# A change to a kernel

A Trainium2 kernel in raw Bass. Each change is traced through the code before it is run; then its result is given, and at the end why.

## The inputs

From the reference program:

~~~python
kernel_name = 'mk_gnn_preln_d4_gnn_r8_8488b8'
~~~

The reference program's inputs, by name, type and shape:

~~~text
x: float32 [6250, 128]
src: int32 [106250]
dst: int32 [106250]
edge_type_8: int32 [106250]
L0_gnn_Wl1: float32 [128, 128]
L0_gnn_bl1: float32 [128]
L0_gnn_Wr1: float32 [128, 128]
L0_gnn_gamma: float32 [128]
L0_gnn_beta: float32 [128]
L0_gnn_Wl2: float32 [128, 128]
L0_gnn_bl2: float32 [128]
L0_gnn_Wr2: float32 [128, 128]
L1_gnn_bases: float32 [2, 4, 128, 128]
L1_gnn_comp: float32 [2, 9, 4]
L1_gnn_root: float32 [2, 128, 128]
L1_gnn_bias: float32 [2, 128]
L2_gnn_W1: float32 [128, 128]
L2_gnn_b1: float32 [128]
L2_gnn_W2: float32 [128, 128]
L2_gnn_b2: float32 [128]
L2_gnn_gamma: float32 [128]
L2_gnn_beta: float32 [128]
L3_gnn_node_anchor: float32 [5, 128]
L3_gnn_attn_w: float32 [5, 128]
L3_gnn_attn_b: float32 [5]
L3_gnn_edge_anchor: float32 [5, 128]
L3_gnn_edge_w: float32 [5, 256]
L3_gnn_edge_b: float32 [5]
~~~

## The kernel

This version passes the check below. Parts that the changes do not touch are left out, as marked.

~~~python
import concourse.bass as bass
from concourse import mybir
from concourse.alu_op_type import AluOpType as ALU
from contextlib import ExitStack
FP = mybir.dt.float32
I32 = mybir.dt.int32
BF = mybir.dt.bfloat16
U8 = mybir.dt.uint8
U16 = mybir.dt.uint16
F8 = mybir.dt.float8e4
ACT = mybir.ActivationFunctionType
AX = mybir.AxisListType
P = 128
N = 6250
E = 106250
NB = 50
# ... lines 17 to 20 left out
COLS = CHUNKS * P
GT = 4
# ... lines 23 to 32 left out
R = 8
A5 = 5
PARTS = 3
B5 = PARTS * A5
D5 = 16
HALO = 48
# ... lines 39 to 42 left out
DENSE = 13
# ... lines 44 to 53 left out
UB = 5
UW = UB * 2 * A5
def gnn_stack(nc, x, src, dst, edge_type, Wl1, bl1, Wr1, gamma0, beta0, Wl2, bl2, Wr2,
# ... lines 57 to 59 left out
    with ctx:
        def sb(name, cols, dt=FP, parts=P):
            return ctx.enter_context(nc.sbuf_tensor(name, [parts, cols], dt))
        def sem(name):
            return ctx.enter_context(nc.semaphore(name))
# ... lines 65 to 71 left out
        dst_rows = dram("dst_rows", [COLS * P], I32)
        adj = dram("adj", [TRASH + (1 << 17), 1], U8)
        X = sb("X", NB * P)
        HA = sb("HA", 2 * NB * P)
        H, A = HA[:, 0:NB * P], HA[:, NB * P:2 * NB * P]
        O = sb("O", NB * P)
        HT = sb("HT", SRCS * PARTS * P // 2)
        T, tail = HT[:, 0:NB * P], HT[:, NB * P:]
        blocks = lambda t: t[:, 0:NB * P].rearrange("p (b f) -> p b f", f=P)
        by_feature = lambda t: t[:, 0:NB * P].rearrange("p (b f) -> p f b", f=P)
        X3, H3, O3, T3 = blocks(X), blocks(H), blocks(O), blocks(T)
        A3 = blocks(A)
        Hs = HT[:, :].bitcast(BF)
        Hs4 = Hs.rearrange("p (b t f) -> p b t f", t=PARTS, f=P)
        adj_tile = [A[:, 0:SRCS * P].bitcast(F8), H[:, 0:SRCS * P].bitcast(F8)]
        adj_zero = O[:, SRCS * P:NB * P]
# ... lines 88 to 116 left out
        G = [GS[:, g * GT * P:(g + 1) * GT * P] for g in range(4)]
        G3 = [t.rearrange("p (j f) -> p j f", f=P) for t in G]
        S = GS[:, 4 * GT * P:]
        S3 = [S[:, i * GT * 2 * P:(i + 1) * GT * 2 * P].rearrange("p (j d) -> p j d", d=2 * P) for i in range(2)]
        S_pair = [S[:, i * 2 * GT * WINDOW:(i + 1) * 2 * GT * WINDOW].rearrange("p (j d) -> p j d", d=WINDOW) for i in range(2)]
        dst_b = [tail[:, i * GT * P:(i + 1) * GT * P].bitcast(I32) for i in range(2)]
# ... lines 123 to 127 left out
        iota = sb("iota", 2 * P)
# ... lines 129 to 148 left out
        in_st, tT = (G[0], G[1]), (G[2], G[3])
        stat = sb("stat", NB)
        stat2 = sb("stat2", NB)
# ... lines 152 to 155 left out
        ext_i = [O[:, a * CHUNKS * EXT:(a + 1) * CHUNKS * EXT].bitcast(I32) for a in range(3)]
        ext3 = [e.rearrange("t (c j) -> t c j", j=EXT) for e in ext_i]
        by_chunk = lambda t: t.rearrange("t (c j) -> t c j", j=EXT)
        cell_key = by_chunk(O[:, 3 * CHUNKS * EXT:3 * CHUNKS * EXT + CHUNKS * EXT // 2].bitcast(U16))
# ... lines 160 to 170 left out
        w_raw = A[:, 0:5 * P].rearrange("p (w f) -> p w f", f=P)
        root_s = A[:, 640:640 + 2 * P].rearrange("p (l o) -> p l o", l=2)
        diag = A[:, 896:896 + 14 * P].rearrange("p (c t) -> p c t", t=P)
        mix = A[:, 2688:2688 + (R + 1) * P].rearrange("p (r f) -> p r f", f=P)
        blk_t = A[:, 3840:3840 + COLS].bitcast(I32)
        blk_f = A[:, 3840 + COLS:3840 + 2 * COLS]
        tile_lo, tile_hi = A[:, 5632:5640], A[:, 5640:5648]
        dst_i, bits_i, mask_i = (H[:, a * COLS:(a + 1) * COLS].bitcast(I32) for a in range(3))
        tmp_i, tmp_f = H[:, 3 * COLS:4 * COLS].bitcast(I32), H[:, 4 * COLS:5 * COLS]
        flag1 = H[:, 5 * COLS:5 * COLS + 16]
        hi_pair = H[:, 5 * COLS + 16:5 * COLS + 16 + COLS // (2 * GT)]
        block_i = H[:, 5 * COLS + 144:5 * COLS + 144 + COLS // GT].bitcast(I32)
# ... lines 183 to 187 left out
        xw_out = [T[:, i * R * P:(i + 1) * R * P] for i in range(4)]
        rest_relation = G[1][:, 0:GT * R].rearrange("p (j r) -> p j r", r=R)
        rest_sel = G[1][:, GT * R:2 * GT * R].rearrange("p (j r) -> p j r", r=R)
        L16 = 4 * GT
        S_l3 = T[:, 0:L16 * P].bitcast(BF).rearrange("p (j d) -> p j d", d=2 * P)
        PRo = T[:, 4096:4096 + NB * 15].rearrange("p (b a) -> p b a", a=15)
        PT = T[:, 4900:4900 + NB * R].rearrange("p (b a) -> p b a", a=R)
# ... lines 195 to 201 stand in the diff
        Qp3 = Qp.rearrange("p (b a) -> p b a", a=B5)
        Q = A[:, 5260:5260 + NB * A5]
        Q3 = Q.rearrange("p (b a) -> p b a", a=A5)
        of_tiles = lambda at, a: A[:, at:at + L16 * a].rearrange("p (j a) -> p j a", a=a)
        p_rows = [of_tiles(5520 + i * L16 * R, R) for i in range(2)]
        z5, y5, d5 = (of_tiles(5800 + i * L16 * A5, A5) for i in (0, 1, 3))
        m5 = A[:, 6120:6120 + L16]
        r5 = A[:, 6136:6136 + L16]
        b5p = A[:, 6152:6152 + L16 * B5 // 2].bitcast(BF).rearrange("p (j a) -> p j a", a=B5)
        products_p = tail[:, 1152:1152 + LOOKED * 245].rearrange("p (j a d) -> p j a d", d=49, a=A5)
        Pp = tail[:, 1888:1888 + NB * B5 // 2].bitcast(BF)
        Pp_part = [Pp[:, t * NB * A5:(t + 1) * NB * A5] for t in range(PARTS)]
        src_rows = tail[:, 2264:2264 + LOOKED * P // 2].bitcast(BF)
        hi_p = tail[:, 2456:2456 + LOOKED * 49].rearrange("p (j d) -> p j d", d=49)
        iota_b = tail[:, 2604:2604 + P].bitcast(BF)
        n5 = [T[:, 5300 + i * NB * A5:5300 + (i + 1) * NB * A5].rearrange("p (b a) -> p b a", a=A5) for i in range(3)]
        zeros = Wcat[0][:, 0:4 * P]
        anchors = Wcat[1][0:UW, 0:UB * P]
        psum = ctx.enter_context(nc.psum_tensor("psum", [P, 8 * 512], FP))
        bank = [psum[:, i * 512:(i + 1) * 512] for i in range(8)]
        by_dst = psum[:, 0:2 * 512]
        b5 = bank[3][:, 0:L16 * A5].rearrange("p (j a) -> p j a", a=A5)
        looked_p = [bank[7][:, 0:245], bank[7][:, 245:490], bank[6][:, 0:245]]
        iota49 = bank[3][:, L16 * A5:L16 * A5 + 49]
# ... lines 226 to 257 left out
        h_ready = sem("h_ready")
# ... lines 259 to 267 left out
        multiplied_d = sem("multiplied_d")
# ... lines 269 to 278 left out
        anchors_clear = sem("anchors_clear")
# ... lines 280 to 302 left out
        dst_in = [sem(f"dst_in{i}") for i in range(2)]
        oht_abs = sem("oht_abs")
# ... lines 305 to 310 left out
        evac_d = sem("evac_d")
# ... lines 312 to 323 left out
        soft_in = sem("soft_in")
        soft_exp = sem("soft_exp")
        soft_mul = sem("soft_mul")
        lo_abs = sem("lo_abs")
        lo_ready = sem("lo_ready")
        ready5 = sem("ready5")
        parts5 = sem("parts5")
# ... lines 331 to 336 stand in the diff
        rest_staged = sem("rest_staged")
        rest_gathered = [sem(f"rest_gathered{z}") for z in range(7)]
        rest_step = [sem(f"rest_step{z}") for z in range(7)]
        rest_windows = sem("rest_windows")
        rest_summed = sem("rest_summed")
        rest_added = sem("rest_added")
        rest_counted = sem("rest_counted")
# ... lines 344 to 350 left out
        HOP1, PROJ, ANCHOR = range(3)
        BY_DVE, BY_ACT = (PROJ,), (HOP1, ANCHOR)
        TO_SAGE1, TO_SAGE2, TO_GIN = range(3)
        blocks_in = lambda i: {PROJ: 2, ANCHOR: UB}.get(i, 1)
        steps_of = lambda i: NB // blocks_in(i)
        steps_before = lambda i, of=range(3): sum(steps_of(l) for l in of if l < i)
# ... lines 357 to 361 left out
        def in_pairs(eng, body):
            body(0, 0, 0)
            body(1, 1, 0)
            with eng.Fori(1, DENSE // 2) as it:
# ... lines 366 to 368 left out
        def in_fours(eng, body, steps):
# ... lines 370 to 372 left out
            with eng.Fori(1, rounds + 1) as it:
# ... lines 374 to 377 left out
        def turn_before(turn, lag):
            return (turn[0], turn[1] - lag) if turn[1] >= lag else (turn[0] - 1, turn[1] - lag + 4)
        def is_block(b, *these):
            return isinstance(b, int) and b in these
        class Chain:
            def __init__(self, eng, sem):
                self.eng, self.sem, self.n = eng, sem, 0
            def __call__(self, ins):
                self.n += 1
                ins.then_inc(self.sem, 1)
# ... lines 388 to 395 left out
        def _(sp):
# ... lines 397 to 408 left out
            def clear_adjacency(first, last, done):
                for g in range(first, last):
                    group = adj[g << 22:(g + 1) << 22, :].rearrange("(p c) o -> p (c o)", p=P)[:, 0:SRCS * GW]
                    sp.dma_start(group.rearrange("p (a c) -> p a c", c=GW),
                                 adj_zero.bitcast(U8).unsqueeze(1).broadcast_to([P, SRCS, GW])).then_inc(done, 16)
# ... lines 414 to 426 left out
            sp.dma_start(X3[:, 0:48, :], x[0:48 * P, :].rearrange("(b p) f -> p b f", p=P)).then_inc(x_in, 16)
            sp.dma_start(X3[0:LAST, 48, :], x[48 * P:N, :]).then_inc(x_in, 16)
# ... lines 429 to 433 left out
            loads += [(root_s, root.rearrange("l i o -> i l o")),
                      (comp_b[:, :], comp.rearrange("l r n -> (l r n)").partition_broadcast(P)),
                      (W1s[:, :], W1), (W2s[:, :], W2)]
            loads += [(row, v.partition_broadcast(P)) for row, v in (
# ... lines 438 to 447 left out
            sp.dma_start(dst_rows.rearrange("(c t p) -> t c p", p=P, c=CHUNKS), ext3[1][:, :, HALO:HALO + P]).then_inc(dst_out, 16)
            def load_adjacency(q, groups):
                for g in groups:
# ... lines 451 to 454 left out
                    if q == TO_GIN and g == 0:
                        sp.wait_ge(combined, 2 * HOP_BLOCKS)
                    if g == 1:
                        sp.wait_ge(split_done, 5 * (q + 1))
                        sp.wait_ge(table_in, (48, 80, 128)[q])
                    elif q * DENSE + g > 1:
                        sp.wait_ge(multiplied_d, q * DENSE + g - (1 if g else 0))
                    tile = adj_tile[g % 2].bitcast(U8)
                    group = adj[g << 22:(g + 1) << 22, :].rearrange("(p c) o -> p (c o)", p=P)
# ... lines 464 to 470 stand in the diff
                        sp.wait_ge(oht_abs, k + 1)
                        sp.dma_start(dst_b[s][:, :], dst_rows[bass.ds(edge, GT * P)].partition_broadcast(P)).then_inc(dst_in[s], 16)
            def store_h(first, last):
                in_table = h_table.rearrange("(b p) f -> p b f", p=P)
                sp.dma_start(in_table[:, first:last, :], H3[:, first:last, :]).then_inc(table_in, 16)
            def store_normed(v, norm, first):
                sp.wait_ge(h_first, first)
                store_h(0, NORM_DVE // 2)
                sp.wait_ge(h_ready, v)
# ... lines 480 to 487 left out
            sp.wait_ge(h_ready, 2)
# ... lines 489 to 497 left out
            def store_first(b, node, place):
                sp.wait_ge(evac_d, steps_before(HOP1) + b + 3)
# ... lines 500 to 502 left out
            with sp.Fori(0, NB // 4) as it:
# ... lines 504 to 508 left out
            sp.dma_start(xw_rows(1, HOP_BLOCKS * P), xw_out[(NB - 1) % 4].rearrange("p (r f) -> p r f", f=P)).then_inc(pads_stored, 16)
            with sp.Fori(0, HOP_BLOCKS) as b:
                sp.wait_ge(hop_evac_d, b + 2)
                sp.sem_inc(sp_turn, 1)
                sp.wait_ge(hop_evac_a, b + 2)
                sp.dma_start(xw_rows(1, sp.snap(b * P, min_val=0, max_val=(HOP_BLOCKS - 1) * P)),
                             xw_out[0].rearrange("p (r f) -> p r f", f=P)).then_inc(hop_stored, 16)
# ... lines 516 to 521 stand in the diff
            for j in range(UB):
                for i, anchor in enumerate((node_anchor, edge_anchor)):
                    row = (2 * j + i) * A5
                    sp.dma_start(anchors[row:row + A5, j * P:(j + 1) * P], anchor).then_inc(anchors_in, 16)
            group_destinations(GROUPS + 4)
            with if_rest(sp):
                sp.wait_ge(rest_table, 2)
                sp.dma_start(q_table.rearrange("(b p) a -> p b a", p=P), Q3).then_inc(rest_table_in, 16)
            sp.wait_ge(evac_d, steps_before(ANCHOR) + steps_of(ANCHOR) // 2 + 2)
            sp.dma_start(out[0:NB // 2 * P, :].rearrange("(b p) f -> p b f", p=P), X3[:, 0:NB // 2, :]).then_inc(stored, 16)
            sp.wait_ge(evac_d, steps_before(ANCHOR) + steps_of(ANCHOR) + 2)
            sp.dma_start(out[NB // 2 * P:48 * P, :].rearrange("(b p) f -> p b f", p=P), X3[:, NB // 2:48, :]).then_inc(stored, 16)
            sp.dma_start(out[48 * P:N, :], X3[0:LAST, 48, :]).then_inc(stored, 16)
            sp.wait_ge(stored, 48)
        @block.gpsimd
        def _(pool):
            nc.gpsimd.iota(iota[:, :], [[1, 2 * P]], base=0, channel_multiplier=0,
                           allow_small_or_imprecise_dtypes=True).then_inc(consts, 1)
            nc.gpsimd.iota(iota_p[:, :], [[0, 1]], base=0, channel_multiplier=1,
                           allow_small_or_imprecise_dtypes=True).then_inc(consts, 1)
            nc.gpsimd.iota(trash_i, [[1, COLS]], base=0, channel_multiplier=1 << 10,
                           allow_small_or_imprecise_dtypes=True).then_inc(consts, 1)
            def gather(to, table, idx, done):
                nc.gpsimd.indirect_dma_start(out=to, out_offset=None, in_=table,
                                             in_offset=bass.IndirectOffsetOnAxis(ap=idx, axis=0)).then_inc(done, 16)
            def gather_pass(l, table):
                with pool.Fori(0, ITERS // 2) as i2:
# ... lines 549 to 582 left out
            def gather_rest(z, *tables):
                with if_rest(pool):
# ... lines 585 to 588 left out
                    with pool.Fori(0, GROUPS) as k:
# ... lines 590 to 610 left out
            nc.gpsimd.memset(O[:, :], 0.0).then_inc(rest_cleared, 1)
            gather_rest(REST_GIN, (h_table, P))
            pool.wait_ge(table_in, 144)
            with pool.Fori(0, ITERS // 2) as i2:
                for u in range(2):
# ... lines 616 to 619 left out
                    for t in range(LOOKED, L16):
# ... lines 621 to 623 left out
        def _(act):
            def sqrt(to, of, v):
                act.wait_ge(to_root, v)
                nc.scalar.activation(to, of, ACT.Sqrt).then_inc(rooted, 1)
            def stage_columns(l, it, u):
                if not is_block(it, 0, 1):
                    act.wait_ge(windows_summed, GROUPS * l + it * 4)
                nc.scalar.activation(stage16[u][:, :], xw_i[:, bass.ds(it * L16, L16)], ACT.Copy).then_inc(idx_staged, 1)
            def evacuate_next(b):
# ... lines 633 to 635 left out
                nc.scalar.activation(A[:, bass.ds(b * P, P)], bank[4][:, 0:P], ACT.Identity,
                                     bias=hop_bias[:, 1:2]).then_inc(hop_evac_a, 1)
            def stage_pass(l):
# ... lines 639 to 646 left out
                with act.Fori((LAG + 1) // 2, ITERS // 2 - 1) as i2:
# ... lines 648 to 654 left out
            def one_hot_rows(it, g, to, used, used_at, meanwhile=None):
                k = it * 4 + g
                act.wait_ge(dst_in[g % 2], 16 * (it * 2 + g // 2 + 1))
                act.wait_ge(used, used_at)
                nc.scalar.activation(to[0], dst_b[g % 2][:, :], ACT.Abs, bias=neg_row[0][:, bass.ds(k, 1)])
                nc.scalar.activation(to[1], dst_b[g % 2][:, :], ACT.Abs, bias=neg_row[1][:, bass.ds(k, 1)]).then_inc(oht_abs, 1)
                if meanwhile:
                    meanwhile()
                act.wait_ge(oht_abs, k + 3)
                nc.scalar.activation(to[0], to[0], ACT.Relu, bias=1.0, scale=-1.0)
                nc.scalar.activation(to[1], to[1], ACT.Relu, bias=1.0, scale=-1.0).then_inc(oht_ready, 1)
            def block_loop(i, stage_block=None, late=None):
                w = width_in(i)
                parts = UW if i == ANCHOR else P
                steps = steps_of(i)
                def body(b, s, turn):
                    n = steps_before(i) + b
                    if stage_block and is_block(b, 0):
                        act.wait_ge(transposed, n + 2)
                        for first in range(2):
                            stage_block(first, first).then_inc(staged_a, 1)
                    act.wait_ge(transposed, n + 3)
                    act.wait_ge(multiplied, n + 1)
                    if i == HOP1:
                        act.wait_ge(evac_d, n + 1)
                    nc.scalar.activation(tT[s][0:parts, 0:w], bank[6 + s][0:parts, 0:w], ACT.Copy).then_inc(t_copied, 1)
                    if stage_block and not is_block(b, steps - 2, steps - 1):
                        stage_block(b + 2, s).then_inc(staged_a, 1)
                    if late and not is_block(b, 0):
                        late(b - 1, 1 - s, turn_before(turn, 1))
                in_fours(act, body, steps)
                if late:
                    late(steps - 1, (steps - 1) % 2, ((steps - 1) // 4, (steps - 1) % 4))
            def normalise(norm):
                act.wait_ge(scales_ready, norm)
                with act.Fori(0, NORM_ACT_STEPS) as it:
                    for j in range(5):
                        b = it * 5 + NORM_DVE + j
                        last = nc.scalar.activation(H[:, bass.ds(b * P, P)], X[:, bass.ds(b * P, P)], ACT.Relu,
                                                    bias=neg_mean[:, bass.ds(b, 1)], scale=stat2[:, bass.ds(b, 1)])
                    last.then_inc(h_act, 1)
            def stage_h(b, s):
                return nc.scalar.activation(in_st[s][:, 0:P], H[:, bass.ds(b * P, P)], ACT.Copy)
            def split(q):
                def middle(c):
                    act.wait_ge(split_rest, 5 * q + c + 1)
                    at = slice(c * 10, min(SRCS, c * 10 + 10))
                    nc.scalar.activation(Hs4[:, at, 1, :], halves_of[c % 2][:, 0:at.stop - at.start, :], ACT.Copy).then_inc(split_mid, 1)
                for c in range(5):
                    at = slice(c * 10, min(SRCS, c * 10 + 10))
                    nc.scalar.activation(Hs4[:, at, 0, :], H3[:, at, :], ACT.Copy).then_inc(split_high, 1)
                    if c:
                        middle(c - 1)
                middle(4)
            def turn_own(q, roots):
                def norm(g):
                    at = bass.ds(g * 4, blocks_of(g))
                    act.wait_ge(to_root, g + roots + 1)
                    nc.scalar.activation(stat2[:, at], stat[:, at], ACT.Sqrt).then_inc(rooted, 1)
                def body(g, s, pair):
                    w = blocks_of(g) * P
                    act.wait_ge(multiplied_d, q * DENSE + g + 1)
# ... lines 717 to 728 left out
            act.sem_inc(oht_abs, 2)
# ... lines 730 to 739 left out
            sqrt(stat2[:, :], stat[:, :], 1)
            normalise(1)
            act.wait_ge(prep_done, 1)
            act.wait_ge(h_act, NORM_ACT_STEPS)
            act.wait_ge(h_ready, 1)
            split(TO_SAGE1)
            turn_own(TO_SAGE1, 1)
            sqrt(sd[:, :], var[:, :], DENSE + 2)
            act.wait_ge(h_ready, 2)
            split(TO_SAGE2)
            turn_own(TO_SAGE2, DENSE + 2)
            sqrt(stat2[:, :], stat[:, :], 2 * DENSE + 3)
            normalise(2)
            def evacuate(m, s, turn):
                act.wait_ge(multiplied, steps_before(HOP1) + m + 3)
                to = xw_out[turn[1]]
                if not is_block(turn[0], 0):
                    act.wait_ge(xw_stored[turn[1]], 16 * turn[0])
                nc.scalar.activation(to[:, 4 * P:8 * P], bank[3 + 2 * s][:, :], ACT.Copy).then_inc(evac_a, 1)
            act.wait_ge(h_ready, 3)
            act.wait_ge(h_act, NORM_ACT_STEPS * 2)
            block_loop(HOP1, stage_h, evacuate)
            stage_pass(0)
            stage_pass(1)
            sqrt(stat2[:, :], stat[:, :], 2 * DENSE + 4)
            normalise(3)
            act.wait_ge(h_ready, 4)
            act.wait_ge(h_act, NORM_ACT_STEPS * 3)
# ... lines 768 to 779 stand in the diff
            def rows_ahead(it, u, g):
                lo = lo_l3[u][:, g * GT:(g + 1) * GT, :]
                def source_distances():
                    act.wait_ge(scattered, 4 if isinstance(it, int) else it * 4 + g - 3)
                    for j in range(GT):
                        last = nc.scalar.activation(lo[:, j, :], iota[:, 0:P], ACT.Abs,
                                                    bias=neg_lo[:, bass.ds(it * L16 + g * GT + j, 1)])
                    last.then_inc(lo_abs, 1)
                one_hot_rows(it, g, [oht_l3[:, g, h, :] for h in range(2)], q_looked, it * 4 + g + 1,
                             source_distances if g < 2 else None)
                if g < 2:
                    act.wait_ge(lo_abs, it * 2 + g + 1)
                    nc.scalar.activation(lo, lo, ACT.Relu, bias=1.0, scale=-1.0).then_inc(lo_ready, 1)
# ... lines 793 to 804 stand in the diff
                    rows_ahead(it + 1, 1 - u, 0)
                    act.wait_ge(soft_in, it + 2)
                    nc.scalar.activation(y5, z5, ACT.Exp).then_inc(soft_exp, 1)
                    stage_16(it + 2, u)
                    rows_ahead(it + 1, 1 - u, 1)
                    copy_sources(it + 1)
                    for g in range(2, 4):
                        rows_ahead(it + 1, 1 - u, g)
            with if_rest(act):
                with act.Fori(0, GROUPS) as k:
                    act.wait_ge(rest_soft, k + 1)
                    nc.scalar.activation(y5[:, 0:GT, :], z5[:, 0:GT, :], ACT.Exp).then_inc(rest_exp, 1)
            act.wait_ge(u_ready, 1)
            block_loop(ANCHOR, lambda b, s: nc.scalar.activation(in_st[s][:, 0:UW], U[:, bass.ds(b * UW, UW)], ACT.Copy))
        @block.tensor
        def _(pe):
# ... lines 821 to 826 left out
            def count_same(n, first, last, width, ahead, behind, first_step):
                for k in range(1, n + 1):
                    pe.wait_ge(same_ready, first_step + k)
                    e = same[k % 2]
                    for i, lo in enumerate(range(first, last, 4)):
# ... lines 832 to 835 left out
                        done = nc.tensor.matmul(bank[behind + i][:, 0:cols], ident_b[:, :], e[:, lo - first:hi - first, HALO - k:HALO - k + P],
                                                start=(k == 1 and ahead != behind), stop=(k == n))
                    done.then_inc(same_used, 1)
# ... lines 839 to 880 left out
            def first_blocks(k, groups):
                return nc.values_load_multi_w_load_instructions(
                    blk_i[0:1, bass.ds(k, groups)], engines=[mybir.EngineType.PE], min_val=0, max_val=NB - 2)[1]
# ... lines 884 to 896 left out
            def sum_pass(l, of_block):
# ... lines 898 to 912 left out
                with pe.Fori(0, LAG) as it:
                    iteration(it, None)
                with pe.Fori(LAG, ITERS) as it:
# ... lines 916 to 918 left out
            def rest_pass(z):
                with if_rest(pe):
                    if z == REST_SAGE1:
                        pe.sem_inc(dense_steps, 5 * DENSE)
                    with pe.Fori(0, GROUPS) as k:
                        pe.wait_ge(rest_gathered[z], 16 * GT * (k + 1))
                        pe.sem_inc(pe_turn, 1)
                        with pe.Fori(0, WINDOWS) as w:
# ... lines 927 to 937 left out
            def multiply(q, between, after=None):
                def body(g, s, pair):
# ... lines 940 to 957 left out
                    if q != TO_GIN:
# ... lines 959 to 973 left out
                    last.then_inc(multiplied_d, 1)
# ... lines 975 to 989 left out
            def gin():
                def hidden(g, s):
                    w = blocks_of(g) * P
                    pe.wait_ge(agg_copied, TO_GIN * DENSE + g + 2)
                    pe.wait_ge(hidden_a, g)
                    nc.tensor.matmul(bank[4][:, 0:w], W1s[:, :], agg_s[s][:, 0:w], start=True, stop=True).then_inc(hidden_d, 1)
                def products(g, s):
                    pe.wait_ge(hidden_a, g + 1)
                    pe.wait_ge(products_d, TO_GIN * DENSE + g)
# ... lines 999 to 1002 left out
                multiply(TO_GIN, {12: hidden, 30: products})
            def block_loop(i, products, first=None):
                w = width_in(i)
                lag = 2 if first else 1
                def body(b, s, turn):
                    n = steps_before(i) + b
                    if i in BY_DVE:
                        pe.wait_ge(staged_d, steps_before(i, BY_DVE) + b + 1)
                    if i in BY_ACT:
                        pe.wait_ge(staged_a, steps_before(i, BY_ACT) + b + 1)
                    pe.wait_ge(t_copied, n + 1)
                    for c in range(0, w, P):
                        last = nc.tensor.transpose(bank[6 + s][:, c:c + P], in_st[s][:, c:c + P], ident[:, :])
                    last.then_inc(transposed, 1)
                    if first and not is_block(b, 0):
                        early(b - 1, 1 - s)
                    if not is_block(b, *range(lag)):
                        product(b - lag, (s + lag) % 2)
                def early(m, s):
                    pe.wait_ge(t_copied, steps_before(i) + m + 3)
                    first(m, s)
                def product(m, s):
                    if not first:
                        pe.wait_ge(t_copied, steps_before(i) + m + 3)
                    pe.wait_ge(evac_d, steps_before(i) + m + 1)
                    products(m, s).then_inc(multiplied, 1)
                in_fours(pe, body, steps_of(i))
                if first:
                    early(steps_of(i) - 1, (steps_of(i) - 1) % 2)
                for m in range(steps_of(i) - lag, steps_of(i)):
                    product(m, m % 2)
# ... lines 1034 to 1050 left out
            block_loop(HOP1, first_products)
# ... lines 1052 to 1063 left out
            block_loop(PROJ, project)
# ... lines 1065 to 1074 left out
            def by_source(u, t):
                return nc.tensor.matmul(bank[2][:, 0:245], lo_l3[u][:, t, :], M_l3[:, t, :],
# ... lines 1077 to 1082 left out
            def add_zeros(start):
                for i, cols in enumerate((4 * P, 4 * P, 245)):
                    last = nc.tensor.matmul(bank[i][:, 0:cols], ident[:, :], zeros[:, 0:cols],
                                            start=start, stop=not start, skip_group_check=True)
                return last
            def turn_sources(it, u):
                pe.wait_ge(lo_ready, it * 2 + 1)
                for j in range(LOOKED):
                    last = nc.tensor.transpose(bank[6][:, j * P:(j + 1) * P], lo_l3[u][:, j, :], ident[:, :])
                last.then_inc(src_turned, 1)
            def look_up_sources(it):
                pe.wait_ge(src_copied, it + 1)
                for j in range(LOOKED):
                    for t in range(PARTS):
                        last = nc.tensor.matmul(looked_p[j], src_rows[:, j * P:(j + 1) * P], Pp_part[t].rearrange("p (a b) -> p a b", a=A5)[:, :, 0:49],
# ... lines 1098 to 1108 stand in the diff
                    it = i2 * 2 + u
                    first = first_blocks(it * 4 + 4, 1)
                    pe.wait_ge(logits_done, it + 2)
                    look_up_logits(it + 1, 1 - u, first)(0)
                    pe.wait_ge(p_taken, it + 1)
                    turn_sources(it + 1, 1 - u)
# ... lines 1115 to 1132 left out
            with if_rest(pe):
                with pe.Fori(0, GROUPS) as k:
# ... lines 1135 to 1137 left out
                    with pe.Fori(0, WINDOWS) as w:
# ... lines 1139 to 1143 left out
            def anchor_sums(m, s):
                nc.tensor.matmul(bank[2 + 2 * s][:, 0:3 * P], tT[s][0:UW, 0:P], anchors[:, 0:3 * P], start=True, stop=True)
                return nc.tensor.matmul(bank[3 + 2 * s][:, 0:(UB - 3) * P], tT[s][0:UW, 0:P], anchors[:, 3 * P:UB * P], start=True, stop=True)
            pe.wait_ge(anchors_in, 16 * 2 * UB)
            block_loop(ANCHOR, anchor_sums)
        @block.vector
        def _(dve):
# ... lines 1151 to 1157 left out
            def root(ins):
                roots[0] += 1
                ins.then_inc(to_root, 1)
                dve.wait_ge(rooted, roots[0])
            def node_sum(ins):
                sums[0] += 1
                ins.then_inc(to_sum, 1)
# ... lines 1165 to 1167 left out
            dve.sem_inc(evac_d, 2)
# ... lines 1169 to 1180 left out
            V.memset(X3[:, 48:NB, :], 0.0).then_inc(cleared, 1)
# ... lines 1182 to 1184 left out
            ch(V.tensor_scalar(ident[:, :], iota[:, 0:P], iota_p[:, :], None, ALU.is_equal))
# ... lines 1186 to 1238 left out
            for half, (lo, hi) in enumerate(((P, 5 * P), (5 * P, COLS))):
                ch(V.tensor_copy(repeat[:, lo:hi], bank[2 + half][:, 0:hi - lo]))
                ins = V.scalar_tensor_tensor(repeat[:, lo:hi], repeat[:, lo:hi], float(P), bank[half][:, 0:hi - lo], ALU.mult, ALU.add)
                ch(ins) if half == 0 else ins.then_inc(repeats_ready, 1)
# ... lines 1243 to 1245 left out
            ch(V.tensor_reduce(tile_lo[:, 0:CHUNKS], raw_f3[1], AX.X, ALU.min))
            ch(V.tensor_reduce(tile_hi[:, 0:CHUNKS], raw_f3[1], AX.X, ALU.max))
# ... lines 1248 to 1252 left out
            def all_row_stats(of):
                with dve.Fori(0, NB // 10) as it:
# ... lines 1255 to 1260 left out
            def layer_norm(taken=0):
                normed[0] += 1
                if taken == 0:
                    all_row_stats(X)
# ... lines 1265 to 1273 left out
                V.tensor_scalar(stat[:, :], total[:, :], 1.0 / NCHANNELS, EPS, ALU.mult, ALU.add).then_inc(to_root, 1)
# ... lines 1275 to 1277 left out
                ch(V.tensor_tensor(H3[:, mine, :], X3[:, mine, :], of_block(mean, mine), ALU.subtract))
                dve.wait_ge(rooted, roots[0])
                ch(V.reciprocal(stat2[:, :], stat2[:, :]))
                V.scalar_tensor_tensor(neg_mean[:, :], mean[:, :], -1.0, stat2[:, :], ALU.mult, ALU.mult).then_inc(scales_ready, 1)
                for at, ready in ((slice(0, NORM_DVE // 2), h_first), (slice(NORM_DVE // 2, NORM_DVE), h_ready)):
                    V.scalar_tensor_tensor(H3[:, at, :], H3[:, at, :], 0.0, of_block(stat2, at), ALU.max, ALU.mult).then_inc(ready, 1)
            def wait_for_normed(v):
                dve.wait_ge(h_ready, v)
# ... lines 1286 to 1352 left out
            class Steps:
                def __init__(self, sem, k, steps, done=0, more=0):
                    self.sem, self.at, self.n, self.steps = sem, k * steps + done, 0, steps + more
                def __call__(self, ins):
                    self.n += 1
                    assert self.n <= self.steps
                    ins.then_inc(self.sem, 1)
# ... lines 1360 to 1414 left out
            def split(of, rest, parts, then):
                split_into(of, rest, [parts[:, :, t * A5:(t + 1) * A5] for t in range(PARTS)], then)
            def split_into(of, rest, parts, then):
                then(V.tensor_copy(parts[0], of))
                then(V.tensor_tensor(rest, of, parts[0], ALU.subtract))
                then(V.tensor_copy(parts[1], rest))
                then(V.tensor_tensor(rest, rest, parts[1], ALU.subtract))
                then(V.tensor_copy(parts[2], rest))
# ... lines 1423 to 1456 left out
            def block_loop(i, evacuate, stage_block=None, lag=1):
                def body(b, s, turn):
                    if stage_block and is_block(b, 0):
                        dve.wait_ge(transposed, steps_before(i) + 2)
                        stage_block(b, s).then_inc(staged_d, 1)
                    if stage_block and not is_block(b, steps_of(i) - 1):
                        dve.wait_ge(transposed, steps_before(i) + b + 2)
                        stage_block(b + 1, 1 - s).then_inc(staged_d, 1)
                    if not is_block(b, *range(lag)):
                        out_of_psum(b - lag, (s + lag) % 2, turn_before(turn, lag))
                def out_of_psum(m, s, turn):
                    dve.wait_ge(multiplied, steps_before(i) + m + 3)
                    evacuate(m, s, turn).then_inc(evac_d, 1)
                in_fours(dve, body, steps_of(i))
                for m in range(steps_of(i) - lag, steps_of(i)):
                    out_of_psum(m, m % 2, (m // 4, m % 4))
                dve.wait_ge(evac_d, steps_before(i) + steps_of(i) + 2)
# ... lines 1474 to 1495 left out
            def sage(q, bias):
# ... lines 1497 to 1520 left out
                def squared_norm(then, g):
# ... lines 1522 to 1531 left out
                    V.scalar_tensor_tensor(stat[:, at], mean[:, at], P / 2.0, total[:, at], ALU.mult, ALU.add).then_inc(to_root, 1)
                def scaled(then, g):
# ... lines 1534 to 1543 left out
                    if q == TO_SAGE2:
# ... lines 1545 to 1549 left out
                        statistics(X, g).then_inc(row_stats_in, 1)
                def body(g, s, pair):
                    n = q * DENSE + g
                    nb = blocks_of(g)
                    dve.wait_ge(multiplied_d, n + 1)
# ... lines 1555 to 1581 left out
            def gin():
                def body(g, s, pair):
                    n = TO_GIN * DENSE + g
                    w = blocks_of(g) * P
                    dve.wait_ge(multiplied_d, n + 1)
# ... lines 1587 to 1593 left out
                def deviate(g):
                    dve.wait_ge(products_d, g + (TO_GIN * DENSE + 1))
                    return deviations(Steps(norm_step, g, 2, SAGE_STEPS, 1), g)
                def add_bias(g):
                    nb = blocks_of(g)
                    dve.wait_ge(multiplied_w, TO_GIN * DENSE + g + 1)
# ... lines 1600 to 1605 left out
            def edge_columns():
                dve.wait_ge(ranges_b, 1)
                for i, (to, op) in enumerate(((lo_g, ALU.min), (hi_g, ALU.max))):
                    for half, cols in enumerate((4 * P, 3 * P)):
                        ch(V.tensor_reduce(to[:, half * P:half * P + cols // GT],
                                           bank[4 + 2 * i + half][:, 0:cols].rearrange("p (g j) -> p g j", j=GT), AX.X, op))
                of_pair = lambda t: t.rearrange("p (g j) -> p g j", j=2)
                ch(V.tensor_reduce(lo_pair[:, :], of_pair(lo_g[:, :]), AX.X, ALU.min))
                ch(V.tensor_reduce(hi_pair, of_pair(hi_g[:, :]), AX.X, ALU.max))
# ... lines 1615 to 1633 left out
            def needs_rest():
                top = lambda i, of: ch(V.reduce_max(flag1[:, i:i + 1], of, AX.X))
# ... lines 1636 to 1640 left out
                ch(V.tensor_tensor(of_group, of_group, iota[:, 0:GROUPS], ALU.is_le))
                top(1, of_group)
                for i, (groups, most) in enumerate(((8, 4), (16, 8), (48, 20))):
                    ch(V.tensor_scalar(of_group[:, 0:groups], hi_g[:, 0:groups], float(most), None, ALU.is_ge))
                    top(2 + i, of_group[:, 0:groups])
# ... lines 1646 to 1664 left out
                V.reduce_max(rest_f[:, :], flag1[:, 0:10], AX.X).then_inc(flagged, 1)
# ... lines 1666 to 1674 left out
                V.memset(stat[:, :], 0.0).then_inc(prep_done, 1)
# ... lines 1676 to 1706 left out
            V.memset(O[:, :], 0.0).then_inc(prep_over, 1)
# ... lines 1708 to 1713 left out
            ch(V.reduce_sum(rest_deg[:, :], counts[:, :].rearrange("p (b r) -> p b r", r=R), AX.X))
# ... lines 1715 to 1718 left out
            for at, ready in zip(halves, (h_first, h_ready)):
                ch(V.tensor_tensor(T3[:, at, :], O3[:, at, :], over_half(sd[:, :]), ALU.mult))
                V.tensor_tensor(H3[:, at, :], T3[:, at, :], over_half(mu[:, :]), ALU.add).then_inc(ready, 1)
            dve.wait_ge(h_ready, 2)
            split_h(TO_SAGE2)
            ch(V.memset(O[:, :], 0.0))
# ... lines 1725 to 1732 left out
            def evacuate(m, s, turn):
                if not is_block(turn[0], 0):
                    dve.wait_ge(xw_stored[turn[1]], 16 * turn[0])
                V.tensor_copy(xw_out[turn[1]][:, 0:4 * P], bank[2 + 2 * s][:, :])
                V.tensor_scalar(at_block(A, m), bank[s][:, 0:P], hop_bias[:, 0:1], None, ALU.add)
                return V.tensor_copy(at_block(O, m), tT[s][:, 0:P])
            def combine_first(b):
                dve.wait_ge(hop_evac_d, b + 1)
                V.scalar_tensor_tensor(hop_sum[:, :], at_block(A, b), 0.0, at_block(O, b), ALU.max, ALU.add).then_inc(combined, 1)
            def evacuate_next(b):
# ... lines 1743 to 1745 left out
                V.tensor_copy(at_block(O, b), hop_sum[:, :]).then_inc(hop_evac_d, 1)
            def combine_second(b):
                V.scalar_tensor_tensor(hop_sum[:, :], at_block(O, b), 0.5, at_block(A, b), ALU.mult, ALU.add).then_inc(combined, 1)
            def add_turned(b):
                dve.wait_ge(hop_turned, b + 1)
                V.scalar_tensor_tensor(at_block(X, b), bank[6][:, 0:P], 0.5, at_block(X, b), ALU.mult, ALU.add).then_inc(hop_added, 1)
                dve.wait_ge(hop_added, b + 2)
                dve.sem_inc(dve_turn, 1)
                V.bn_stats(row_stats[:, bass.ds(b * 6, 6)], at_block(X, b)).then_inc(row_stats_in, 1)
# ... lines 1755 to 1757 left out
            block_loop(HOP1, evacuate)
# ... lines 1759 to 1766 left out
            split_h(TO_GIN)
            dve.wait_ge(rest_cleared, 1)
            rest_pass(REST_GIN, src_i)
            ch(V.tensor_tensor(X3, X3, by_feat(BE2), ALU.add))
            gin()
            batch_norm(GA2, lambda half: V.tensor_tensor(T3[:, halves[half], :], O3[:, halves[half], :], over_half(mu[:, :]), ALU.subtract))
            for at in halves:
# ... lines 1774 to 1801 stand in the diff
            def take_sources(it, u):
                dve.wait_ge(p_looked, it + 1)
                chosen = hi_p.unsqueeze(2).broadcast_to([P, LOOKED, A5, 49])
                V.tensor_tensor(products_p[:, 0:2], bank[7][:, 0:490].rearrange("p (j a d) -> p j a d", d=49, a=A5), chosen[:, 0:2], ALU.mult)
                V.tensor_tensor(products_p[:, 2], bank[6][:, 0:245].rearrange("p (a d) -> p a d", a=A5), chosen[:, 2],
                                ALU.mult).then_inc(p_taken, 1)
                dve.wait_ge(p_taken, it + 1)
                return V.reduce_sum(p_rows[u][:, 0:LOOKED, 0:A5], products_p, AX.X)
# ... lines 1810 to 1812 left out
            with dve.Fori(0, ITERS // 2) as i2:
                for u in range(2):
                    it = i2 * 2 + u
                    step = [0]
                    def then(ins, meanwhile=None):
                        step[0] += 1
                        ins.then_inc(soft_step, 1)
# ... lines 1820 to 1822 left out
                    def columns(g):
                        dve.wait_ge(scattered_d, it * 4 + g + 1)
                        for t in range(g * GT, (g + 1) * GT):
                            V.tensor_scalar(S_l3[:, t, :], iota_b, dl[:, bass.ds(it * L16 + t, 1)], None, ALU.is_equal)
                    def source_rows(g):
                        for t in range(g * GT, (g + 1) * GT):
                            V.tensor_scalar(lo_l3[u][:, t, :], iota[:, 0:P], neg_lo[:, bass.ds(it * L16 + t, 1)], 0.0,
                                            ALU.add, ALU.is_equal)
                    def block_columns():
                        dve.wait_ge(parts5, it + 1)
                        V.tensor_tensor(hi_l3, iota49.unsqueeze(1).broadcast_to([P, L16, 49]),
                                        over(src_hi[:, bass.ds(it * L16, L16)], L16, 49), ALU.is_equal)
# ... lines 1835 to 1840 left out
                    dve.wait_ge(gathered16[u], 16 * (L16 - LOOKED) * (i2 + 1))
                    dve.wait_ge(q_looked, it * 4 + 4 + 4)
                    then(V.reduce_sum(z5, bank[4 + u][:, 0:L16 * B5].rearrange("p (j t a) -> p j a t", t=PARTS, a=A5), AX.X),
# ... lines 1844 to 1848 left out
                    then(V.reduce_max(m5, z5, AX.X))
                    V.tensor_tensor(z5, z5, over(m5, L16, A5), ALU.subtract).then_inc(soft_in, 1)
# ... lines 1851 to 1853 left out
                    dve.wait_ge(soft_exp, it + 2)
                    then(V.reduce_sum(r5, y5, AX.X), lambda: columns(3))
                    then(V.reciprocal(r5, r5))
                    V.tensor_tensor(b5, y5, over(r5, L16, A5), ALU.mult).then_inc(soft_mul, 1)
                    dve.wait_ge(soft_mul, it + 1)
                    groups = iter(range(4))
                    def interleaved(ins):
                        g = next(groups, None)
                        if g is None:
                            ins.then_inc(parts5, 1)
                        else:
                            then(ins, lambda: by_block_and_anchor(g))
                    split(b5, d5, b5p, interleaved)
# ... lines 1867 to 1872 left out
            for first, last in ((0, 32), (32, 49)):
                ch(V.reduce_sum(n5[1][:, first:last, :], in_parts[:, first:last], AX.X))
            ch(V.tensor_tensor(n5[1][:, 0:49, :], n5[1][:, 0:49, :], bank[2][:, 0:245].rearrange("p (b a) -> p b a", a=A5), ALU.add))
            V.tensor_scalar(U3[:, 0:49, A5:2 * A5], n5[1][:, 0:49, :], 0.5, None, ALU.mult).then_inc(u_ready, 1)
            def add_anchors(m, s, turn):
                for to, sums in ((X[:, bass.ds(m * UB * P, 3 * P)], bank[2 + 2 * s][:, 0:3 * P]),
                                 (X[:, bass.ds(m * UB * P + 3 * P, (UB - 3) * P)], bank[3 + 2 * s][:, 0:(UB - 3) * P])):
                    last = V.tensor_tensor(to, to, sums, ALU.add)
                return last
            block_loop(ANCHOR, add_anchors)
# ... lines 1883 to 1901 left out
~~~

## The check

Each version is built for the chip and then run in the instruction-level simulator with its race detector on. The run must end, and the outputs must be finite and agree with the reference within bounds. A version can fail by a data race, a semaphore race, a deadlock, NaN or inf, wrong values, a read of memory that it has not written, or a refusal by the build. The simulator fills memory that was never written with NaN and refuses most reads of bytes that still belong to an earlier tile. The race detector takes semaphore waits and drains, with what follows from them, as order. Queue order serves between TensorE's matmuls and transposes, except in the row-tile case below; on another engine it does not order a compute instruction's write after an earlier compute instruction's read, whatever the distance. It also counts as data races, when nothing orders them, two engines on one PSUM bank and 32-partition quadrant, reads included; two matmuls from different row tiles of one tiling mode into one bank and quadrant; and two Pool instructions in which different Q7 cores both read or both write the same 16 partitions, the cores being counted from each operand's start partition. A wait on an engine's compute instruction covers its earlier compute instructions. Most reads of SBUF or PSUM bytes last written under another tensor's name are refused, padding included.

## Change 1, to the kernel above

~~~diff
--- before.py
+++ after.py
@@ -195,7 +195,7 @@
         U = S[:, 0:NB * 2 * A5]
         U3 = U[:, :].rearrange("p (b a) -> p b a", a=2 * A5)
         M_l3 = O[:, 0:L16 * 245].rearrange("p (j m) -> p j m", m=245)
-        lo_l3 = [t.rearrange("p (j d) -> p j d", d=P) for t in (O[:, 3920:3920 + L16 * P], A[:, 2048:2048 + L16 * P])]
+        lo_l3 = [t.rearrange("p (j d) -> p j d", d=P) for t in (A[:, 2048:2048 + L16 * P], O[:, 3920:3920 + L16 * P])]
         oht_l3 = A[:, 0:2048].bitcast(BF).rearrange("p (g h e) -> p g h e", g=4, h=2)
         hi_l3 = A[:, 4096:4096 + L16 * 49].rearrange("p (j d) -> p j d", d=49)
         Qp = A[:, 4880:4880 + NB * B5 // 2].bitcast(BF)
@@ -331,6 +331,7 @@
         scattered = sem("scattered")
         scattered_d = sem("scattered_d")
         zeros_done = sem("zeros_done")
+        q_split = sem("q_split")
         scat_all = sem("scat_all")
         rest_table = sem("rest_table")
         rest_table_in = sem("rest_table_in")
@@ -464,7 +465,7 @@
                     for h, (a, b) in enumerate(((0, 25 * GW), (25 * GW, SRCS * GW))):
                         sp.dma_start(tile[:, a:b], group[:, a:b]).then_inc(adj_in[g % 2][h], 16)
             def group_destinations(groups):
-                with sp.Fori(0, groups // 2) as it:
+                with sp.Fori(GT // 2, groups // 2) as it:
                     for s in range(2):
                         k = it * 2 + s
                         edge = sp.snap(k * (GT * P), min_val=0, max_val=(groups - 1) * GT * P)
@@ -516,6 +517,10 @@
             load_adjacency(TO_GIN, range(1))
             store_normed(4, 3, 4)
             load_adjacency(TO_GIN, range(1, DENSE))
+            sp.wait_ge(multiplied_d, (TO_GIN + 1) * DENSE)
+            for k in range(GT):
+                sp.wait_ge(oht_abs, k + 1)
+                sp.dma_start(dst_b[k % 2][:, :], dst_rows[k * GT * P:(k + 1) * GT * P].partition_broadcast(P)).then_inc(dst_in[k % 2], 16)
             sp.wait_ge(p_ready, 1)
             sp.dma_start(p_table.rearrange("(b p) a -> p b a", p=P), PT).then_inc(table_in, 16)
             sp.wait_ge(anchors_clear, 1)
@@ -768,12 +773,6 @@
             split(TO_GIN)
             relu_hidden()
             sqrt(sd[:, :], var[:, :], 2 * DENSE + 5)
-            sqrt(stat2[:, :], stat[:, :], 2 * DENSE + 6)
-            normalise(4)
-            act.wait_ge(h_ready, 5)
-            block_loop(PROJ)
-            act.wait_ge(soft_in, 1)
-            nc.scalar.activation(n5[0], n5[0], ACT.Exp).then_inc(soft_exp, 1)
             def stage_16(it, u):
                 act.wait_ge(logits_done, it + 1)
                 nc.scalar.activation(stage16[u][:, :], src_i[:, bass.ds(it * L16, L16)], ACT.Copy).then_inc(idx16, 1)
@@ -793,12 +792,18 @@
             def copy_sources(it):
                 act.wait_ge(src_turned, it + 1)
                 nc.scalar.activation(src_rows, bank[6][:, 0:LOOKED * P], ACT.Copy).then_inc(src_copied, 1)
+            act.wait_ge(multiplied_d, (TO_GIN + 1) * DENSE)
+            for g in range(4):
+                rows_ahead(0, 0, g)
+            sqrt(stat2[:, :], stat[:, :], 2 * DENSE + 6)
+            normalise(4)
             stage_16(0, 0)
             stage_16(1, 1)
-            act.wait_ge(zeros_done, 1)
-            for g in range(4):
-                rows_ahead(0, 0, g)
+            act.wait_ge(h_ready, 5)
+            block_loop(PROJ)
             copy_sources(0)
+            act.wait_ge(soft_in, 1)
+            nc.scalar.activation(n5[0], n5[0], ACT.Exp).then_inc(soft_exp, 1)
             with act.Fori(0, ITERS // 2) as i2:
                 for u in range(2):
                     it = i2 * 2 + u
@@ -1098,11 +1103,13 @@
                                                 start=(t == 0), stop=(t == PARTS - 1))
                 last.then_inc(p_looked, 1)
             pe.wait_ge(zeros_done, 1)
+            turn_sources(0, 0)
             add_zeros(True)
+            pe.wait_ge(q_split, 1)
             lookup = look_up_logits(0, 0, first_blocks(0, 4))
             for g in range(4):
                 lookup(g)
-            turn_sources(0, 0)
+            pe.wait_ge(q_split, 2)
             look_up_sources(0)
             with pe.Fori(0, ITERS // 2) as i2:
                 for u in range(2):
@@ -1774,28 +1781,37 @@
                 ch(V.tensor_tensor(T3[:, at, :], T3[:, at, :], over_half(sd[:, :]), ALU.mult))
             ch(V.tensor_tensor(X3, X3, T3, ALU.add))
             layer_norm()
+            V.memset(PT, 0.0)
+            V.tensor_copy(iota_b, iota[:, :])
+            V.memset(U[:, :], 0.0)
+            V.tensor_copy(iota49, iota[:, 0:49])
+            V.memset(anchors, 0.0).then_inc(anchors_clear, 1)
+            V.memset(zeros, 0.0).then_inc(zeros_done, 1)
+            dve.wait_ge(zeros_done, 1)
             wait_for_normed(5)
-            block_loop(PROJ, lambda m, s, turn: V.tensor_copy(T[:, bass.ds(m * 30 + 4096, 30)], bank[2 + s][:, 0:30]),
-                       lambda b, s: V.tensor_copy(in_st[s][:, 0:2 * P], H[:, bass.ds(b * 2 * P, 2 * P)]))
             anchors_of = lambda t: t.unsqueeze(1).broadcast_to([P, NB, A5])
-            ch(V.memset(PT, 0.0))
+            def project_out(m, s, turn):
+                V.tensor_tensor(X[:, bass.ds(m * 2 * P, 2 * P)], X[:, bass.ds(m * 2 * P, 2 * P)], H[:, bass.ds(m * 2 * P, 2 * P)], ALU.add)
+                return V.tensor_copy(T[:, bass.ds(m * 30 + 4096, 30)], bank[2 + s][:, 0:30])
+            block_loop(PROJ, project_out, lambda b, s: V.tensor_copy(in_st[s][:, 0:2 * P], H[:, bass.ds(b * 2 * P, 2 * P)]))
             V.tensor_copy(PT[:, :, 0:A5], PRo[:, :, A5:2 * A5]).then_inc(p_ready, 1)
             ch(V.tensor_tensor(Q3, PRo[:, :, 2 * A5:3 * A5], anchors_of(ab[:, A5:]), ALU.add))
-            split(Q3, n5[2], Qp3, ch)
-            split_into(PRo[:, :, A5:2 * A5], n5[2], [t.rearrange("p (a b) -> p b a", a=A5) for t in Pp_part], ch)
-            ch(V.tensor_copy(iota_b, iota[:, :]))
-            ch(V.memset(U[:, :], 0.0))
-            ch(V.tensor_copy(iota49, iota[:, 0:49]))
-            V.memset(zeros, 0.0).then_inc(zeros_done, 1)
+            def counted(sem):
+                def split_step(ins):
+                    done[0] += 1
+                    ch(ins) if done[0] % 5 else ins.then_inc(sem, 1)
+                return split_step
+            done = [0]
+            split(Q3, n5[2], Qp3, counted(q_split))
             ch(V.tensor_tensor(n5[0], PRo[:, :, 0:A5], anchors_of(ab[:, 0:A5]), ALU.add))
             ch(V.reduce_max(stat[:, :], n5[0], AX.X))
             V.tensor_tensor(n5[0], n5[0], over(stat[:, :], NB, A5), ALU.subtract).then_inc(soft_in, 1)
+            dve.wait_ge(q_split, 1)
+            split_into(PRo[:, :, A5:2 * A5], n5[2], [t.rearrange("p (a b) -> p b a", a=A5) for t in Pp_part], counted(q_split))
             dve.wait_ge(soft_exp, 1)
             ch(V.reduce_sum(stat[:, :], n5[0], AX.X))
             ch(V.reciprocal(stat2[:, :], stat[:, :]))
             ch(V.tensor_tensor(U3[:, :, 0:A5], n5[0], over(stat2[:, :], NB, A5), ALU.mult))
-            V.memset(anchors, 0.0).then_inc(anchors_clear, 1)
-            ch(V.tensor_tensor(X3, X3, H3, ALU.add))
             def source_blocks(it):
                 return V.tensor_tensor(hi_p, iota49.unsqueeze(1).broadcast_to([P, LOOKED, 49]),
                                        over(src_hi[:, bass.ds(it * L16, LOOKED)], LOOKED, 49), ALU.is_equal)
~~~

### Trace

1. The diff in order.
 - `lo_l3` swaps halves: index 0 is now A[2048:4096] and index 1 is O[3920:5968].
 - A semaphore `q_split` is added.
 - `group_destinations` starts at `GT // 2` = 2 instead of 0. SP loads groups 0..3 itself after `multiplied_d` reaches 39.
 - ACT runs `rows_ahead(0, 0, g)`, `normalise(4)` and `stage_16` before `block_loop(PROJ)`, and loses its `zeros_done` wait. `copy_sources(0)` and the Exp come after PROJ.
 - PE runs `turn_sources(0, 0)` and `add_zeros(True)` right after `zeros_done`. It waits `q_split` 1 before the lookups and 2 before `look_up_sources(0)`.
 - DVE moves the memsets of PT, U, anchors and zeros, and the copies `iota_b` and `iota49`, ahead of PROJ. The X += H add moves into `project_out`, and the splits count on `q_split`.

2. `lo_l3[0]` in A[2048:4096]. Its neighbours are `oht_l3` at A[0:2048] and `hi_l3` at A[4096:4880], so nothing overlaps. A last held `adj_tile[0]`. Group 12 of GIN is read by PE until `multiplied_d` = 3*13 = 39, and ACT waits for exactly 39 first. `normalise(4)` writes H, which is the other half of HA. `lo_l3[1]` in O is first written by `rows_ahead(1, 1, 0)` in the loop, after ACT passed `soft_in` 1, which lies behind the DVE's uses of O in the norms. This closes on the printed lines.

3. `dst_b` and `oht_abs`. `dst_b` lies in tail[0:1024], which was part of Hs. PE reads Hs until 39, and SP waits for 39. `oht_abs` starts at 2.
 - k=0 waits 1 and k=1 waits 2, so both pass at once.
 - k=2 waits 3, met by the ACT's Abs of g=0. k=3 waits 4, met by g=1.
 - ACT waits `dst_in[0]` 16, `dst_in[1]` 16, then 32 and 32.
 - All four loads are issued before SP blocks on `p_ready`, so no cycle forms. The later loop begins at it=2, k=4, waiting 5, so no group is missed or repeated.

4. The initial credits of `q_looked`, `scattered` and `logits_done`. ACT now needs `q_looked` ≥ 1..4, `scattered` ≥ 4 and `logits_done` ≥ 2 before PROJ. DVE waits `q_looked` at it*4+8 for iteration 0, so a credit of 4 is given somewhere. The lines that give these credits are left out. If they stood behind PROJ this would deadlock, but no printed line shows that.

5. Moved DVE writes.
 - `iota_b` at tail[2604:2732] comes after GIN's multiplies.
 - PT at T[4900:5300] follows the chained `X3 + T3`, and PROJ writes T[4096:4846], so they are disjoint.
 - `iota49` is bank 3, columns 80:129. PROJ's products are read from columns 0:30 of bank 3. By the Trainium skill's page on PSUM, a start matmul clears written-bits over the bank and not data, so the iota values stay. PE's first PROJ step waits `staged_d`, which is behind the DVE's `zeros_done` wait.
 - zeros and anchors are in Wcat. Its loading and its use by PROJ are in left-out lines, and a 30-column projection fits neither 512-wide tile.

6. `project_out`. X[m*256:+256] += H on the same range. H's ACT part is covered by `wait_for_normed(5)`, which also closes ACT's reads of X in `normalise(4)`. Staging only reads H. Steps m=0..24 cover 50 blocks once. The final `evac_d` wait of the loop covers these adds before the anchor sums.

7. `q_split`. `split` gives five instructions, and the fifth increments `q_split` to 1. DVE waits 1 before `split_into` reuses `n5[2]`. `split_into` calls 6..10, and the tenth increments to 2. PE waits 1 for Qp and 2 for `Pp_part`. The wait at 2 has one source and the order is sound.

8. `turn_sources(0, 0)` writes bank 6, columns 0:384. The last user of bank 6 is ACT's copy of PROJ step 24 (s=0). PE's `product(24, 0)` waits `t_copied >= steps_before(i) + 27`, and that copy is done. `copy_sources(0)` follows PROJ on ACT and waits `src_turned` 1, so there is no cycle.

9. `add_zeros(True)` writes `bank[i]` for i = 0, 1, 2, the last over columns 0:245. Which waits separate it from the DVE's reads of bank 2 in PROJ? `project_out` reads `bank[2 + s][:, 0:30]`, and for m=24, s=0, that is bank 2. Formerly `zeros_done` was incremented by a memset after the whole DVE loop, whose tail waits `evac_d`. PE's wait on it therefore closed the evacuation.

10. Now `zeros_done` is incremented before `wait_for_normed(5)`, so it is already 1 during PROJ. PE's own last wait on the evacuation is in `product(24)`: `evac_d >= steps_before + 25`. With the credit of 2 this means 23 evacuations, m=0..22. m=23 (bank 3) and m=24 (bank 2) are still open.

11. After `product(24)` PE meets `zeros_done` 1 (met), `lo_ready` 1 (met before PROJ on ACT), three transposes, then `add_zeros`. `q_split` 1, which would order it behind the evacuation, is waited for only afterwards. DVE, once `multiplied` shows m=24, first does a 256-column add and then reads bank 2. No semaphore leads from that read to the zero matmul. ACT gives no path either: its `lo_ready` increments precede PROJ, and `t_copied` does not depend on `evac_d` outside HOP1.

12. The same page says TensorE writing and VectorE reading one bank and quadrant need a semaphore. Here even the same columns 0:30 are touched, so the last two blocks of PRo could also read as zeros. Ten lines after `block_loop(PROJ, project)` are left out. `look_up_logits`, which must be defined before its use, may fill them, and no printed line there waits on `evac_d`.

13. Weighing. Destination loads, the A/O swap, `q_split` and the residual add all close. The unordered pair is the PE's `add_zeros(True)` into bank 2 against the DVE's `tensor_copy` from bank 2 for m=24. It is unordered on every schedule, and a race report would precede any value comparison. The forecast is a data race on PSUM bank 2, with the left-out credits and the left-out PE lines as the remaining doubt.

Verdict before the run: it fails with a data race (chance of passing: 12 in 100).

### Result

The version failed with a data race.

~~~text
PsumBankConflict: PSUM bank conflict (core 0): DVE READ(psum) and the earlier PE WRITE(psum) both use PSUM bank 2, partitions 0-31, and nothing orders them: the earlier instruction is PE instruction #11530 and engine DVE is only synchronized with PE instructions through #11524.
Prior Instruction I-11123 :  PE Matmult out=[dt.float32@psum_set+1024:[[4096, 128], [1, 245]]] in=[dt.float32@Wcat0_set:[[1152, 128], [1, 245]], dt.float32@ident_set:[[128, 128], [1, 128]]] start_tensor_calc=True stop_tensor_calc=False tile_size=(128, 128) tile_position=(0, 0) 
Current Instruction I-16593 : DVE TensorCopy out=[dt.float32@HT_set+4816:[[9408, 128], [1, 30]]] in=[dt.float32@psum_set+1024:[[4096, 128], [1, 30]]]  update:S[evac_d]++1
~~~

## Trying a fix

Steps 9 to 11 found this fault. I-11123 is `add_zeros(True)` on bank 2, columns 0:245, PE instruction #11530. I-16593 is the `project_out` copy of columns 0:30, and DVE is synchronized only through #11524. PE must wait for the last `evac_d` increment before the zeros.

~~~diff
--- before.py
+++ after.py
@@ -1105,4 +1105,5 @@
             pe.wait_ge(zeros_done, 1)
             turn_sources(0, 0)
+            pe.wait_ge(evac_d, steps_before(PROJ) + steps_of(PROJ) + 2)
             add_zeros(True)
             pe.wait_ge(q_split, 1)
~~~

With the credit of 2, the awaited count includes m=24, so both open reads of banks 2 and 3 precede the zeros. DVE reaches that count without needing them, and ANCHOR adds to `evac_d` only after this wait, so neither a deadlock nor a semaphore race should arise. The early transposes use bank 6 only. What remains is a second fault in left-out lines, or `iota49` in bank 3 being disturbed by PROJ's start matmuls; both seem less likely than a pass. Chance of passing: 80 in 100.

The patched version passed the check.

The pass confirms the missing edge: PE now starts the zeros only when all 25 PROJ evacuations are counted. It also answers the forecast's doubt about `iota49`, in the simulator only; the patched version was not run on a chip. The wait cures the fault and keeps the whole change. It gives up the overlap of the zero matmuls with the last evacuations. Moving `pe.wait_ge(q_split, 1)` above `add_zeros(True)` would supply the order too, since the DVE increments `q_split` only after its PROJ loop has waited for the last `evac_d`; that form was not run.

## Why change 1 failed

The rule that decides the case is that two engines on one bank and quadrant must be ordered; the check and the Trainium skill's page on PSUM both give it. Before the change, the `zeros_done` increment followed the whole DVE PROJ loop, whose tail waits for the last `evac_d`, so PE's one wait on it also closed the last evacuations.

On a chip that page gives a hardware error and wrong reads, and the last two blocks of `PRo` could also be overwritten first, so a chip is at risk too (not run).

The trace in hindsight. Steps 9 to 11 decided it and hold. One detail of step 5 is false: the `Wcat` tiles are not 512 wide. The message gives `Wcat0` a row of 1152 elements, and `anchors` alone takes columns 0:640 of `Wcat[1]`, so the width says nothing about what PROJ reads. The forecast did not rest on it. The message settles step 12's doubt: no left-out PE line orders the evacuation. Step 4's credits, step 6's `wait_for_normed(5)` and step 5's use of `Wcat` rested on left-out lines. The patched version keeps all of these and passes the simulator, so the feared deadlock over missing credits does not occur there.

To carry over. When an increment is moved ahead of a loop, list everything its waiter relied on besides the named event. Here `zeros_done` also carried the last PSUM evacuation, which the loop's own lagging waits leave open.
